# A change to a kernel

A Trainium2 kernel in raw Bass. Each change is traced through the code before it is run; then its result is given, and at the end why.

## The inputs

From the reference program:

~~~python
kernel_name = 'mk_gnn_resnorm_d4_gnn_r32_29bca6'
~~~

The reference program's inputs, by name, type and shape:

~~~text
x: float32 [3125, 128]
src: int32 [100000]
dst: int32 [100000]
edge_attr_32: float32 [100000, 32]
edge_attr_64: float32 [100000, 64]
edge_weight: float32 [100000]
L0_gnn_msg_w1: float32 [320, 128]
L0_gnn_msg_b1: float32 [128]
L0_gnn_ln1_g: float32 [128]
L0_gnn_ln1_b: float32 [128]
L0_gnn_msg_w2: float32 [128, 128]
L0_gnn_msg_b2: float32 [128]
L0_gnn_upd_w1: float32 [256, 128]
L0_gnn_upd_b1: float32 [128]
L0_gnn_ln2_g: float32 [128]
L0_gnn_ln2_b: float32 [128]
L0_gnn_upd_w2: float32 [128, 128]
L0_gnn_upd_b2: float32 [128]
L1_gnn_beta: float32 [1]
L1_gnn_eps: float32 [1]
L2_gnn_W1: float32 [160, 256]
L2_gnn_b1: float32 [256]
L2_gnn_g1: float32 [256]
L2_gnn_be1: float32 [256]
L2_gnn_W2: float32 [256, 128]
L2_gnn_b2: float32 [128]
L2_gnn_Wu: float32 [256, 128]
L2_gnn_bu: float32 [128]
L2_gnn_gu: float32 [128]
L2_gnn_beu: float32 [128]
L3_gnn_W: float32 [128, 256]
L3_gnn_b: float32 [128]
~~~

## The kernel

This version passes the check below. Parts that the changes do not touch are left out, as marked.

~~~python
import concourse.bass as bass
from concourse import mybir
from contextlib import ExitStack
from dataclasses import dataclass
from typing import Callable
P = 128
N = 3125
NBLK = 25
NPAD = NBLK * P
DUMMY = NPAD - 1
E = 100000
NCH = 784
EP = NCH * P
CB = 4
C2 = 2 * CB
C4 = 4 * CB
NBAT = NCH // CB
NG = NBAT // 2
GE = 2 * CB * P
TR = NPAD + P
# ... lines 21 to 23 left out
MID = 1600
# ... lines 25 to 28 left out
MAGIC = float(0x5f3759df)
EPS = 1e-5
# ... lines 31 to 36 stand in the diff
I32 = mybir.dt.int32
ALU = mybir.AluOpType
ACT = mybir.ActivationFunctionType
AX = mybir.AxisListType.X
class Signal:
    def __init__(self, sems, first, each):
        self.sems, self.first, self.each = sems, first, each
    def of(self, b):
        return self.sems[b % len(self.sems)]
    def at(self, b):
        n = len(self.sems)
        return self.first[b % n] + self.each * (b // n + 1)
class Signals:
    def __init__(self, nc, ctx):
        self.nc, self.ctx, self.sems, self.count = nc, ctx, {}, {}
    def one(self, name):
        return self.ctx.enter_context(self.nc.semaphore(name))
    def take(self, name, turns, n=1, each=1):
# ... lines 55 to 63 left out
class Count:
    def __init__(self, sem):
        self.sem, self.n = sem, 0
    def up(self):
        self.n += 1
        return 1
class Halves:
    def __init__(self, e, own):
        self.e, self.own, self.done = e, own, [None, None]
    def start(self, h, sem, n):
        self.done[h] = (sem, n)
    def one(self, h, fn, says=None):
        if self.done[h]:
            self.e.wait_ge(*self.done[h])
        ins = fn(slice(*HALF[h]))
        if says is None:
            ins.then_inc(self.own.sem, self.own.up())
            self.done[h] = (self.own.sem, self.own.n)
        else:
            ins.then_inc(says.of(h), 1)
            self.done[h] = (says.of(h), says.at(h))
# ... lines 85 to 93 left out
        self.t, self.words, self.at, self.top = t, words, 0, words
    def reset(self):
        self.at, self.top = 0, self.words
# ... lines 97 to 99 left out
    def get(self, *shape, dt=F32):
        n = 1
        for s in shape:
            n *= s
        w = n if dt not in (BF16, F16) else (n + 1) // 2
        w = (w + 7) // 8 * 8
        assert self.at + w <= self.top, (self.at, w)
        v = self.t[:, self.at:self.at + w]
        self.at += w
        if dt != F32:
            v = v.bitcast(dt)
        v = v[:, 0:n]
        if len(shape) == 2:
            v = v.rearrange("p (a b) -> p a b", b=shape[1])
        if len(shape) == 3:
            v = v.rearrange("p (a b c) -> p a b c", b=shape[1], c=shape[2])
        return v
def row(v, n):
    return v.rearrange("(a n) -> a n", a=1).to_broadcast([P, n])
def grow(v, g):
    return row(v[g * GE:(g + 1) * GE], GE)
def bc(v, n=NBLK):
    return v.unsqueeze(1).to_broadcast([P, n, v.shape[1]])
def bf(v, f=P):
    return v.unsqueeze(2).to_broadcast([P, v.shape[1], f])
# ... lines 125 to 127 left out
    return bass.IndirectOffsetOnAxis(ap=ap, axis=0)
# ... lines 129 to 140 left out
def build(nc, A, out):
    with ExitStack() as ctx:
        S = Signals(nc, ctx)
        one, take = S.one, S.take
        def sb(name, shape, dt=F32):
            return ctx.enter_context(nc.sbuf_tensor(name, [P] + shape, dt))
# ... lines 147 to 149 left out
        arena = Arena(sb("arena", [AW]), AW)
        PS = ctx.enter_context(nc.psum_tensor("PS", [P, 4096], F32))
        def bank(i, n=512):
# ... lines 153 to 155 left out
        iotaf = sb("iotaf", [P])
        pcol = sb("pcol", [1])
# ... lines 158 to 165 left out
        loF = sb("loF", [NCH])
        hiF = sb("hiF", [NCH])
        idxG = sb("idxG", [NCH], I32)
        wcol = sb("wcol", [NG])
# ... lines 170 to 181 left out
        small = sb("small", [16, NBLK])
        W1ab = sb("W1ab", [2 * P])
        We = sb("We", [2 * P])
        cols = sb("cols", [8])
# ... lines 186 to 197 left out
        dH = dram("dH", (EP,), F16)
# ... lines 199 to 206 left out
        T0 = dram("T0", (TR, 2 * P))
# ... lines 208 to 217 left out
        own = Count(one("s_own"))
        s_meet = one("s_meet")
        met = [0]
        def new_stage():
# ... lines 222 to 224 left out
            def meet(e, says=None, said=False):
                if not said:
                    (e.drain() if says is None else says()).then_inc(s_meet, 1)
# ... lines 228 to 231 left out
        def center(e, w, n, parts, c, says=None):
            e.tensor_reduce(small[0:parts, 6, c:c + 1], w, AX, ALU.add).then_inc(own.sem, own.up())
            e.wait_ge(own.sem, own.n)
            e.tensor_scalar(small[0:parts, 7, c:c + 1], small[0:parts, 6, c:c + 1], 1.0 / n, None,
                            ALU.mult).then_inc(own.sem, own.up())
            e.wait_ge(own.sem, own.n)
            ins = e.tensor_scalar(w, w, small[0:parts, 7, c:c + 1], None, ALU.subtract)
            if says is None:
                ins.then_inc(own.sem, own.up())
                e.wait_ge(own.sem, own.n)
            else:
                ins.then_inc(says, 1)
# ... lines 244 to 256 left out
        s_const, s_samp, s_table, s_dF = [one(n) for n in ("s_const", "s_samp", "s_table", "s_dF")]
        early = {}
        def edge_lists():
# ... lines 260 to 280 left out
            d0B, rel, out_w = arena.get(NG), arena.get(NG, 8), arena.get(NG, 8)
# ... lines 282 to 301 left out
            ld_w, ld_first, ld_d, ld_m, st = [take(n, t, 1, 16) for n, t in (
# ... lines 303 to 305 left out
            by_pe = {n: k + 1 for k, n in enumerate(("total", "owp"))}
# ... lines 307 to 364 left out
            def sort_dve(e):
                col = keyI.bitcast(F32)
                e.wait_ge(counted.of(0), counted.at(NBLK - KD - 1))
                e.tensor_scalar(keyI, dI, 17, 0x40000000, ALU.logical_shift_left, ALU.bitwise_or
                                ).then_inc(f_own.sem, f_own.up())
# ... lines 370 to 374 left out
                for w in range(NW):
                    e.wait_ge(f_k, 16 * (w + 1))
                    with e.Fori(0, NCH) as j:
                        e.tensor_scalar(jk, keys, col[:, bass.ds(j, 1)], 0.0, ALU.is_lt, ALU.add,
                                        accum_out=rk[:, bass.ds(j, 1)]).then_inc(f_loop, 1)
# ... lines 380 to 392 left out
                for q in range(NQ):
# ... lines 394 to 396 left out
                    e.tensor_copy(O[q % 2][0:FW, :], PS[0:FW, 0:J * P]).then_inc(f_o.of(0), 1)
# ... lines 398 to 403 left out
                e.tensor_copy(dstF[:, 448:784], PS[:, 1536:1872]).then_inc(f_first.of(0), 1)
                e.wait_ge(f_col.of(0), f_col.at(1))
                e.tensor_copy(sampB, PS[:, 3072:3856]).then_inc(f_own.sem, f_own.up())
                e.wait_ge(f_own.sem, f_own.n)
                dve_count(e, range(NBLK), junk[0], f_own)
                e.tensor_scalar(small[:, 0, KD:NBLK], small[:, 0, KD:NBLK], 2.0, -float(NCH), ALU.mult, ALU.add
                                ).then_inc(f_own.sem, f_own.up())
                e.wait_ge(f_own.sem, f_own.n)
            def sort_pe(e):
# ... lines 413 to 429 left out
                e.matmul(PS[:, 3584:3856], onesF[0:1, :], dstF[0:1, 512:784], start=True, stop=True).then_inc(f_col.of(0), 1)
# ... lines 431 to 442 left out
            def sp(e):
# ... lines 444 to 449 left out
                e.dma_start(dI, per_edge(A["dst"][1:EP + 1])).then_inc(ld_d.of(0), 16)
                e.dma_start(dP, per_edge(A["dst"][0:EP])).then_inc(ld_d.of(0), 16)
# ... lines 452 to 459 stand in the diff
                e.dma_start(cols[:, 0:1], A["L0_gnn_ln1_g"].rearrange("(n a) -> n a", a=1)).then_inc(ld_m.of(0), 16)
# ... lines 461 to 467 stand in the diff
                e.dma_start(stored[:, a:b, :], big[:, a:b, :]).then_inc(s_table, 16)
# ... lines 469 to 478 left out
                e.dma_start(per_edge(dH), dHt).then_inc(st.of(0), 16)
# ... lines 480 to 482 left out
                e.wait_ge(st.of(0), st.at(5))
# ... lines 484 to 490 stand in the diff
                    e.wait_ge(ld_x.of(h), ld_x.at(h))
# ... lines 492 to 497 left out
                    if g == 7:
                        e.wait_ge(s_dve, by_dve["part"])
                        e.matmul(PS[:, 3584:3585], onesF[:, :], kt[:, 0:1], start=True, stop=True).then_inc(s_pe, 1)
# ... lines 501 to 503 left out
                e.matmul(PS[:, 4000:4001], onesF[:, :], small[:, 13, 0:1], start=True, stop=True).then_inc(s_pe, 1)
            def dve_count(e, blocks, out, done):
                for b in blocks:
                    e.tensor_scalar(out, sampB, nodeid[:, b:b + 1], 0.0, ALU.is_le, ALU.add,
                                    accum_out=small[:, 0, b:b + 1]).then_inc(done.sem, done.up())
                    e.wait_ge(done.sem, done.n)
            def dve(e):
# ... lines 511 to 517 stand in the diff
                e.tensor_copy(sampB, sampI).then_inc(s_dve, 1)
                e.wait_ge(s_dve, by_dve["first"])
                dve_count(e, range(5), junk[1], own)
                e.wait_ge(ld_d.of(0), ld_d.at(1))
                e.tensor_copy(dFt, dI)
                e.tensor_copy(dPf, dP).then_inc(own.sem, own.up())
                e.wait_ge(own.sem, own.n)
                e.tensor_tensor(kb, dPf, dFt, ALU.is_gt).then_inc(own.sem, own.up())
                e.wait_ge(own.sem, own.n)
                e.tensor_reduce(kt[:, 0:1], kb, AX, ALU.add).then_inc(s_dve, 1)
                dve_count(e, range(5, KD), junk[1], own)
                e.wait_ge(ld_m.of(0), ld_m.at(10))
# ... lines 530 to 537 stand in the diff
                e.tensor_scalar(dHt, dFt, -float(MID), None, ALU.add)
                e.tensor_scalar(wI, wI, beta[:, 0:1], None, ALU.mult).then_inc(s_dve, 1)
                e.tensor_tensor(kt, dFt, dPf, ALU.is_equal).then_inc(own.sem, own.up())
# ... lines 541 to 544 left out
                e.tensor_copy(d0B, sampB.rearrange("p (g c) -> p g c", c=8)[:, :, 0]).then_inc(own.sem, own.up())
                e.wait_ge(own.sem, own.n)
# ... lines 547 to 553 stand in the diff
                e.scalar_tensor_tensor(out=rl, in0=dstF, scalar=-float(DUMMY), in1=fl, op0=ALU.add,
                                       op1=ALU.mult).then_inc(s_dve, 1)
# ... lines 556 to 564 stand in the diff
                e.wait_ge(own.sem, own.n)
                e.tensor_copy(loF[:, :], loI)
                e.tensor_copy(hiF[:, :], hiI)
                e.tensor_scalar(eF[:, :], eF[:, :], beta[:, 0:1], None, ALU.mult)
                e.wait_ge(s_pe, by_pe["owp"])
                e.tensor_copy(flag[:, 0:1], PS[:, 4000:4001])
                e.wait_ge(counted.of(0), counted.at(NBLK - KD - 1))
                e.tensor_scalar(small[:, 2, 0:KD], small[:, 0, 0:KD], -1.0, 0.0, ALU.add, ALU.max)
                e.tensor_scalar(small[:, 2, KD:NBLK], small[:, 0, KD:NBLK], 0.5, float(NCH // 2 - 1), ALU.mult, ALU.add
                                ).then_inc(own.sem, own.up())
                e.wait_ge(own.sem, own.n)
                e.tensor_scalar(small[:, 2, KD:NBLK], small[:, 2, KD:NBLK], 0.0, None, ALU.max
                                ).then_inc(own.sem, own.up())
# ... lines 578 to 584 left out
            def act(e):
                e.wait_ge(s_dve, by_dve["first"])
# ... lines 587 to 591 left out
                    e.activation(flat(big)[:, b0 * 2 * P:(b0 + n) * 2 * P], bank(g % 7, n * 2 * P), ACT.Copy
                                 ).then_inc(te.of(0), 1)
# ... lines 594 to 599 stand in the diff
                e.iota(iotaf[:, :], [[1, P]], base=0, channel_multiplier=0,
                       allow_small_or_imprecise_dtypes=True).then_inc(s_const, 1)
                e.iota(pcol[:, :], [[0, 1]], base=NPAD, channel_multiplier=1,
# ... lines 603 to 609 stand in the diff
                                pattern=[[-1, P]], channel_multiplier=1).then_inc(s_const, 1)
                e.memset(zrow[:, :], 0.0).then_inc(s_const, 1)
                e.memset(onep[:, :], 0.0).then_inc(s_const, 1)
                e.memset(arena.t[:, AW - NPAD:AW], 0.0).then_inc(s_const, 1)
# ... lines 614 to 619 left out
        def edge_rows(e, n0, n, t, c0, sem):
            src = A["ea64T"] if n == 64 else A["ea32T"]
            with e.If(unsorted["sp"] > 0):
                e.dma_start(t, eTs[n0:n0 + n, c0:c0 + GE]).then_inc(sem, 16)
            with e.Else():
                e.dma_start(t, src[:, c0:c0 + GE]).then_inc(sem, 16)
        class Spread:
            def __init__(self, M, n):
                self.M, self.n = M, n
                self.by_pe = [M * j + M - 1 for j in range(n)]
                self.pick_of = {b: j for j, b in enumerate(self.by_pe)}
                self.by_pool = [b for b in range(NBAT) if b not in self.pick_of]
# ... lines 632 to 643 stand in the diff
            def of_group(self, g):
                for b in (2 * g, 2 * g + 1):
# ... lines 646 to 654 stand in the diff
                e.wait_ge(O_.of(0), O_.at(b))
                if s >= 2:
# ... lines 657 to 674 left out
            def dve_count(self, e, g):
# ... lines 676 to 684 stand in the diff
                    before = 14 * s + 4 * (q - 1) + 2 + h if q else 14 * (s - 1) + 12 + h
                    e.wait_ge(self.step.of(0), self.step.at(before))
                w = min(self.W2, self.ng * self.W - q * self.W2)
                for c in range(CB):
                    k = CB * self.by_pe[2 * s + h] + c
# ... lines 690 to 697 stand in the diff
                e.wait_ge(self.oh.of(0), self.oh.at(8 * s + j // 2 * 2 + h))
                if u < 2:
                    e.wait_ge(self.c3.of(0), self.c3.at(2 * s + h))
                if h == 0 and 7 * s + j >= 1:
                    e.wait_ge(self.flushed.of(0), self.flushed.at(7 * s + j - 1))
                for c in range(CB):
                    for k in range(3):
                        ins = e.matmul(self.acc, self.parts[s % 2][h][:, k, c * P:(c + 1) * P],
# ... lines 706 to 714 stand in the diff
                    e.wait_ge(zeroed.of(0), zeroed.at(2 * KT - 1))
                e.wait_ge(self.step.of(0), self.step.at(14 * s + 2 * j + 1))
                a = flat(accT)[:, j * self.W:(j + 1) * self.W]
                e.tensor_tensor(a, a, self.acc, ALU.add).then_inc(self.flushed.of(0), 1)
        def L0_edges():
            meet = new_stage()
            NR = 8
# ... lines 722 to 728 stand in the diff
            sR = [arena.get(GE, dt=F16) for _ in range(2)]
# ... lines 730 to 737 stand in the diff
            Ob, R2 = [r[:, 0:CB, :] for r in OR], [r[:, CB:C2, :] for r in OR]
            Sm = [arena.get(CB, P) for _ in range(6)]
            Vm = [arena.get(CB, P) for _ in range(2)]
            ja = arena.get(C2, P, dt=BF16)
# ... lines 742 to 749 left out
            cs = [arena.get(C2) for _ in range(4)]
            psL = PS[:, 3984:3984 + C2]
            two = [arena.get(CB, dt=I32) for _ in range(2)]
# ... lines 753 to 759 stand in the diff
            DX = arena.get(C2 + 1, NBLK)
            psC = PS[:, 0:1024]
            zz = bank(7, 50 * C2).rearrange("p (c t n) -> p c t n", t=2, n=NBLK)
            gs = take("gs", NBAT, NR, 16 * CB)
            gx = take("gx", NBAT, 1, 16 * C2)
            ld_e, ld_s, ld_w, ld_d = [take(n, NG, 2, 16) for n in ("le", "ls", "lw", "ld")]
            ld_k, ld_t = [take(n, NG, 2, c) for n, c in (("lk", 16), ("lt", 32))]
            so = take("so", NBAT, 2, 16)
            tab = take("tb", CB * len(pk.by_pool), KT, 16)
            ok, C, t_, S1, V, S2, S3, sq, ex, OTd, D, Da = [take(n, NBAT) for n in (
                "ok", "C", "t", "S1", "V", "S2", "S3", "sq", "ex", "OT", "D", "Da")]
# ... lines 771 to 773 left out
            A1, RHd, dm, DXd, mul, red = [take(n, k * NG) for n, k in (
# ... lines 775 to 781 stand in the diff
            sub = [xn[:, b, :] for b in range(NBLK)]
            def sp_rows(e, g):
                if g >= 2:
                    e.wait_ge(C.of(0), C.at(2 * g - 3))
                edge_rows(e, 0, 64, eT[g % 2][0:64, :], g * GE, ld_e.of(g))
                if g >= 2:
                    e.wait_ge(S1.of(0), S1.at(2 * g - 3))
# ... lines 789 to 798 stand in the diff
                e.dma_start(wR[g % 2], grow(wF, g)).then_inc(ld_w.of(g), 16)
            def sp_keep(e, g):
                if g >= 2:
                    e.wait_ge(scan.of(0), scan.at(2 * g - 3))
                e.dma_start(kR[g % 2], grow(keepR, g)).then_inc(ld_k.of(g), 16)
            def sp_node_counts(e):
                e.wait_ge(node.of(0), node.at(0))
                e.dma_start(ubR[0:1].rearrange("(a b) -> a b", a=1), onep[0:1, 0:1]).then_inc(s_ub, 16)
                with nc.allow_non_contiguous_dma(reason="3200 counts, once"):
                    e.dma_start(ubR[1:NPAD + 1].rearrange("(b p) -> p b", p=P), small[:, 4, :],
                                allow_slow_non_contiguous=True).then_inc(s_ub, 16)
            def sp_node_counts_back(e):
                e.wait_ge(s_ub, 32)
                with nc.allow_non_contiguous_dma(reason="3200 counts, once"):
                    e.dma_start(small[:, 5, :], ubR[0:NPAD].rearrange("(b p) -> p b", p=P),
                                allow_slow_non_contiguous=True).then_inc(s_ub, 16)
# ... lines 815 to 821 stand in the diff
                e.dma_start(H[b * CB * P:(b + 1) * CB * P, :].rearrange("(p c) f -> p c f", p=P), bc(zrow[:, 0:P], CB)
                            ).then_inc(st_none.of(0), 16)
            def sp_nodes_ahead(e):
# ... lines 825 to 832 left out
                for i, n in ((4, "L0_gnn_msg_b2"), (5, "L0_gnn_ln2_g"), (6, "L0_gnn_ln2_b")):
                    e.dma_start(cols[:, i:i + 1], A[n].rearrange("(n a) -> n a", a=1)).then_inc(st_none.of(0), 16)
# ... lines 835 to 885 left out
            def pe_C(e, b):
                g, h0 = b // 2, b % 2 * CB * P
                if b % 2 == 0:
                    e.wait_ge(ld_e.of(g), ld_e.at(g))
                    e.wait_ge(ld_t.of(g), ld_t.at(g))
                e.wait_ge(OTd.of(0), OTd.at(b))
# ... lines 892 to 901 stand in the diff
                for c in range(C2):
# ... lines 903 to 905 left out
            def pe_Z(e, g):
# ... lines 907 to 912 left out
                for c in range(C2):
                    ins = e.matmul(bank(7)[:, c * 50:(c + 1) * 50], OL[:, c, :],
                                   RH[:, c, :, :].rearrange("p a b -> p (a b)"), start=True, stop=True)
# ... lines 916 to 922 stand in the diff
                ins.then_inc(Z.of(0), 1)
# ... lines 924 to 929 left out
            def pe(e):
                meet(e)
                for i in range(NBAT + 10):
                    if 0 <= i - 6 < NBAT:
# ... lines 934 to 946 stand in the diff
                e.wait_ge(C.of(0), C.at(b))
                t = flat(Gs[b % NR])
                e.tensor_tensor(t, t, psC, ALU.add).then_inc(t_.of(0), 1)
            def dve_mul(e, b):
                g = b // 2
                ds, dsn = DS[g % 2], DS[(g + 1) % 2]
                e.wait_ge(DXd.of(0), DXd.at(g))
                e.tensor_tensor(ds[:, 0:C2, :], DX[:, 0:C2, :], zz[:, :, 1, :], ALU.mult)
                e.tensor_tensor(ds[:, C2, :], DX[:, C2, :], ds[:, C2, :], ALU.mult).then_inc(mul.of(0), 1)
                e.wait_ge(mul.of(0), mul.at(g))
                e.tensor_reduce(dsn[:, C2, :], ds.rearrange("p s n -> p n s"), AX, ALU.add).then_inc(red.of(0), 1)
            def dve_S1(e, b):
                g, h0 = b // 2, b % 2 * CB * P
# ... lines 960 to 973 left out
            def dve_dm(e, b):
                g = b // 2
                d, dn = DM[g % 2], DM[(g + 1) % 2]
                e.tensor_scalar(d[:, 0:C2, :], zz[:, :, 1, :], 0.5, -BIG, ALU.is_lt, ALU.mult).then_inc(dm.of(0), 1)
                e.wait_ge(dm.of(0), dm.at(4 * g))
                e.tensor_tensor(d[:, 0:C2, :], d[:, 0:C2, :], zz[:, :, 0, :], ALU.add).then_inc(dm.of(0), 1)
                e.wait_ge(dm.of(0), dm.at(4 * g + 1))
                e.tensor_reduce(dn[:, C2, :], d.rearrange("p s n -> p n s"), AX, ALU.max).then_inc(dm.of(0), 1)
                e.wait_ge(dm.of(0), dm.at(4 * g + 2))
                e.tensor_tensor(DX, d, bc(dn[:, C2, :], C2 + 1), ALU.subtract).then_inc(dm.of(0), 1)
# ... lines 984 to 993 left out
            def dve_S2(e, b):
                g, h0 = b // 2, b % 2 * CB * P
# ... lines 996 to 1002 left out
                for k in range(RS + 1):
                    if rooted and k >= 1:
                        dve_rs(e, b - 1, k)
                    if k % 3 == 0:
                        c = k // 3
                        ins = e.tensor_tensor_reduce(Vm[b % 2][:, c, :], Vm[b % 2][:, c, :],
                                                     wR[g % 2][:, h0 + c * P:h0 + (c + 1) * P], 1.0, -BIG,
# ... lines 1010 to 1013 left out
                if b in pk.turn_of:
                    e.scalar_tensor_tensor(out=mF[b % 2], in0=cn[b % 8], scalar=float(EP) / MASK,
                                           in1=srcF[:, CB * b:CB * b + CB], op0=ALU.mult, op1=ALU.add)
                e.tensor_scalar(mm[b % 4], mg[g % 4][:, o:o + CB], -1.0, None, ALU.mult).then_inc(S3.of(0), 1)
            def dve_D(e, b):
                g, o = b // 2, b % 2 * C2
                e.wait_ge(rs.of(0), rs.at(g * (RS + 1) + RS))
                t = Gs[b % NR].rearrange("p c (h f) -> p (c h) f", h=2)
                for k in range(C2 - ND):
                    ins = e.tensor_scalar(t[:, k, :], t[:, k, :], rst[g % 3][:, o + k:o + k + 1], None, ALU.mult)
                ins.then_inc(D.of(0), 1)
            def dve_A(e, b):
# ... lines 1026 to 1048 stand in the diff
                e.tensor_scalar(iA[b % 10], mF[b % 2], float((P - 1) * EP + MID), pcol[:, 0:1], ALU.add, ALU.min).then_inc(S4.of(0), 1)
            def dve_OT(e, b):
# ... lines 1051 to 1058 stand in the diff
                if b % 2 == 0:
# ... lines 1060 to 1062 left out
                e.tensor_tensor_scan(s1[b % 2], kR[g % 2][:, h0:h0 + CB * P], r1,
                                     s1[(b - 1) % 2][:, CB * P - 1:CB * P] if b else 0.0, ALU.mult, ALU.add
                                     ).then_inc(scan.of(0), 1)
            def dve_tools(e):
                for k in range(pk.W2 // P):
                    e.tensor_scalar(pk.iota[:, k * P:(k + 1) * P], iotaf[:, :], float(k * P), None, ALU.add)
# ... lines 1069 to 1075 left out
            def dve_ends(e):
                e.wait_ge(sub_at.of(0), sub_at.at(1))
                e.scalar_tensor_tensor(out=small[:, 4, :], in0=small[:, 2, :], scalar=float(P), in1=small[:, 3, :],
                                       op0=ALU.mult, op1=ALU.add).then_inc(own.sem, own.up())
                e.wait_ge(own.sem, own.n)
                at, hi, lo = [small[:, k, :].bitcast(I32) for k in (5, 6, 7)]
                e.tensor_scalar(at, small[:, 4, :], -1.0, 0.0, ALU.add, ALU.max).then_inc(own.sem, own.up())
# ... lines 1083 to 1086 left out
                e.tensor_scalar(at, at, 7, CB - 1, ALU.logical_shift_right, ALU.bitwise_and
                                ).then_inc(own.sem, own.up())
                e.wait_ge(own.sem, own.n)
                e.tensor_tensor(hi, hi, lo, ALU.bitwise_or).then_inc(own.sem, own.up())
# ... lines 1091 to 1093 left out
            def dve_degrees(e):
                e.wait_ge(s_ub, 48)
                e.tensor_tensor(deg[:, :], small[:, 4, :], small[:, 5, :], ALU.subtract)
                e.tensor_scalar(small[:, 6, :], endI[:, :], -float(EP), None, ALU.add).then_inc(own.sem, own.up())
                e.wait_ge(own.sem, own.n)
                e.tensor_scalar(has[:, :], deg[:, :], 0.5, None, ALU.is_gt).then_inc(own.sem, own.up())
                e.wait_ge(own.sem, own.n)
                e.tensor_tensor(small[:, 6, :], small[:, 6, :], has[:, :], ALU.mult).then_inc(own.sem, own.up())
                e.wait_ge(own.sem, own.n)
                e.tensor_scalar(endI[:, :], small[:, 6, :], float(EP), None, ALU.add)
            def dve(e):
                meet(e)
                e.memset(DM[0][:, C2, :], -BIG)
# ... lines 1107 to 1114 stand in the diff
                    if i == 10:
# ... lines 1116 to 1121 left out
                        dve_degrees(e)
                    if 0 <= i - 3 < NBAT:
# ... lines 1124 to 1130 stand in the diff
                        dve_later(e, (i - 6) // 2)
                    if 0 <= i - 7 < NBAT and (i - 7) % 2:
# ... lines 1133 to 1140 stand in the diff
                    if 0 <= i - 5 < NBAT:
                        dve_D(e, i - 5)
# ... lines 1143 to 1146 left out
                    if 0 <= i - 1 < NBAT:
# ... lines 1148 to 1154 stand in the diff
                e.tensor_copy(Sx[:, :], DS[NG % 2][:, C2, :])
            def act_X(e, b):
# ... lines 1157 to 1185 left out
            def act_O(e, b):
# ... lines 1187 to 1191 left out
                e.activation(flat(OR[b % 2]), PS[:, 2048:3072], ACT.Copy).then_inc(O_.of(0), 1)
# ... lines 1193 to 1247 left out
            def pool_outside(e, b, some):
                halves = T0.rearrange("r (h f) -> (r h) f", f=P)
                with e.If(some > 0):
                    for h in range(2):
                        e.tensor_scalar(two[h], idxG[:, CB * b:CB * b + CB], 2.0, float(1 - h), ALU.mult, ALU.add
                                        ).then_inc(s_two, 1)
                    e.wait_ge(gs.of(b), gs.at(b))
                    e.wait_ge(s_two, 2 * b + 2)
# ... lines 1256 to 1273 left out
            def pool(e):
# ... lines 1275 to 1287 left out
                for i in range(NAH, NBAT + 9):
                    if i == 9:
                        e.wait_ge(st_zero.of(0), st_zero.at(2 * KT - 1))
# ... lines 1291 to 1303 left out
        def gather_ends(e, ends, H, dst, first=0):
# ... lines 1305 to 1318 left out
            def of(self, h):
                return self.half[h].of(0)
            def at(self, h):
                a, b = HALF[h]
                return self.half[h].at(b - a - 1)
# ... lines 1324 to 1341 left out
            def of(self, h):
                return self.sig.of(self.u)
            def at(self, h):
                return self.sig.at(self.u)
# ... lines 1346 to 1367 left out
        def dve_counted(e, base, count):
# ... lines 1369 to 1371 left out
            ins.then_inc(own.sem, own.up())
            e.wait_ge(own.sem, own.n)
        def L0_nodes_L1_table():
            meet = new_stage()
            accT = arena.end(NBLK, P)
# ... lines 1377 to 1545 left out
        def scan_dve(e, b, nh, src, s, kR, ld_k, scan, B, op0, op1, init):
            g, h0, n = b // 2, (b % 2) * CB * P, len(s)
# ... lines 1548 to 1567 left out
        class Picks:
# ... lines 1569 to 1611 left out
            def dve_onehot(self, e, i):
                j, s = self.turn(i - self.lag)
                if j is None:
                    return
                if s == 0:
                    e.wait_ge(self.spread.of(0), self.spread.at(j))
                    if j >= 2:
                        e.wait_ge(self.picked.of(0), self.picked.at(j - 2))
                for n in self.blocks(s):
                    if n in self.on_dve:
                        e.tensor_scalar(self.OH[j % 2][:, n, :], self.sB[j % len(self.sB)], nodeid[:, n:n + 1], None,
                                        ALU.is_equal).then_inc(self.oh.of(0), 1)
# ... lines 1624 to 1641 left out
        def L1_edges():
# ... lines 1643 to 1645 left out
            NC = 4
# ... lines 1647 to 1653 left out
            by_pool, by_pe, turn_of = pk.by_pool, pk.by_pe, pk.turn_of
# ... lines 1655 to 1662 left out
            eq, er = [arena.get(256) for _ in range(NC)], [arena.get(256) for _ in range(NC)]
# ... lines 1664 to 1673 left out
            cutA, cutD, summed, first = take("sq", 2), take("t", 2), take("C", 2 * pk.n), take("r", pk.n)
# ... lines 1675 to 1952 left out
        def L2_edges():
# ... lines 1954 to 1961 left out
            eT = [arena.get(GE, dt=BF16) for _ in range(3)]
# ... lines 1963 to 1971 left out
            psC = PS[:, 0:1024]
# ... lines 1973 to 1976 left out
            C, t_, sq, D, T, r_, W, scan, B, O_ = [take(n, NBAT) for n in (
# ... lines 1978 to 2017 left out
            def pe_C(e, b):
                g, h0 = b // 2, (b % 2) * CB * P
# ... lines 2020 to 2254 left out
        def L3_edges():
# ... lines 2256 to 2262 left out
            by_pool, by_pe, turn_of = pk.by_pool, pk.by_pe, pk.turn_of
# ... lines 2264 to 2439 left out
def kernel(**inputs):
# ... lines 2441 to 2453 left out
    W = a.pop("L3_gnn_W")
# ... lines 2455 to 2460 left out
    feed, A = {}, {}
    for name, v in arrays.items():
        feed[f"in_{name}"] = np.ascontiguousarray(v)
        A[name] = nc.dram_tensor(f"in_{name}", v.shape, mybir.dt.from_np(v.dtype), kind="ExternalInput").ap()
# ... lines 2465 to 2468 left out
~~~

## The check

Each version is built for the chip and then run in the instruction-level simulator with its race detector on. The run must end, and the outputs must be finite and agree with the reference within bounds. A version can fail by a data race, a semaphore race, a deadlock, NaN or inf, wrong values, a read of memory that it has not written, or a refusal by the build. The simulator fills memory that was never written with NaN and refuses most reads of bytes that still belong to an earlier tile.

## Change 1, to the kernel above

~~~diff
--- before.py
+++ after.py
@@ -31,6 +31,7 @@
 RS = 11
 NOB = 8
 HALF = ((0, 16), (16, NBLK))
+WIN = 63
 F32 = mybir.dt.float32
 BF16 = mybir.dt.bfloat16
 F16 = mybir.dt.float16
@@ -452,8 +453,9 @@
                 e.dma_start(sI, per_edge(A["src"])).then_inc(ld_m.of(0), 16)
                 e.dma_start(wI, per_edge(A["edge_weight"])).then_inc(ld_m.of(0), 16)
                 e.dma_start(beta[:, :], row(A["L1_gnn_beta"], 1)).then_inc(ld_m.of(0), 16)
+                e.wait_ge(s_const, 1)
                 e.dma_start(We[0:64, 0:P], w1[2 * P:2 * P + 64, :]).then_inc(ld_m.of(0), 16)
-                e.dma_start(We[64:65, 0:P], A["L0_gnn_msg_b1"].rearrange("(a n) -> a n", a=1)).then_inc(ld_m.of(0), 16)
+                e.dma_start(We[127:128, 0:P], A["L0_gnn_msg_b1"].rearrange("(a n) -> a n", a=1)).then_inc(ld_m.of(0), 16)
                 e.dma_start(srcI[:, :], A["srcC"][:, :]).then_inc(ld_m.of(0), 16)
                 e.dma_start(dC, A["dstC"][:, :]).then_inc(ld_m.of(0), 16)
                 e.dma_start(eF[:, :], A["ewC"][:, :]).then_inc(ld_m.of(0), 16)
@@ -461,7 +463,7 @@
                 e.dma_start(cols[:, 1:2], A["L0_gnn_ln1_b"].rearrange("(n a) -> n a", a=1)).then_inc(ld_m.of(0), 16)
                 e.dma_start(epsc[:, :], row(A["L1_gnn_eps"], 1)).then_inc(ld_m.of(0), 16)
                 stored = T0[0:NPAD, :].rearrange("(b p) d -> p b d", p=P)
-                e.wait_ge(s_const, 10)
+                e.wait_ge(s_const, 11)
                 e.dma_start(T0[NPAD:TR, :].rearrange("p (a n) -> p a n", n=P), bc(zrow[:, 0:P], 2)).then_inc(s_table, 16)
                 a, b = HALF[0]
                 e.wait_ge(te.of(0), te.at(b // 2 - 1))
@@ -484,7 +486,7 @@
                 e.wait_ge(s_table, 48)
                 e.wait_ge(s_dF, 16)
             def pe(e):
-                e.wait_ge(s_const, 8)
+                e.wait_ge(s_const, 9)
                 e.wait_ge(s_dve, by_dve["w1"])
                 for g, (b, n) in enumerate(GT):
                     h = int(b >= HALF[0][1])
@@ -511,7 +513,7 @@
                 e.wait_ge(ld_w.of(0), ld_w.at(1))
                 center(e, W1ab[:, 0:P], P, P, 0)
                 center(e, W1ab[:, P:2 * P], P, P, 1, s_dve)
-                e.wait_ge(s_const, 8)
+                e.wait_ge(s_const, 9)
                 e.tensor_scalar(minus[:, :], nodeid[:, :], -1.0, None, ALU.mult)
                 e.tensor_scalar(half[:, :], nodeid[:, :], 0.5, None, ALU.add)
                 e.wait_ge(ld_first.of(0), ld_first.at(0))
@@ -530,8 +532,8 @@
                 e.tensor_copy(sFt, sI)
                 e.wait_ge(s_pe, by_pe["total"])
                 e.tensor_copy(flag[:, 1:2], PS[:, 3584:3585]).then_inc(s_dve, 1)
-                center(e, We[0:65, 0:P], P, 65, 2)
-                e.tensor_copy(We[0:65, P:2 * P], We[0:65, 0:P])
+                center(e, We[:, 0:P], P, P, 2)
+                e.tensor_copy(We[:, P:2 * P], We[:, 0:P])
                 with is_unsorted(e, "dve"):
                     sort_dve(e)
                 e.tensor_scalar(sHt, sFt, -float(MID), None, ALU.add)
@@ -547,7 +549,7 @@
                 e.tensor_tensor(rel, dstF.rearrange("p (g c) -> p g c", c=8), bf(d0B, 8), ALU.subtract
                                 ).then_inc(own.sem, own.up())
                 e.wait_ge(own.sem, own.n)
-                e.tensor_scalar(out_w, rel, float(P), None, ALU.is_ge).then_inc(own.sem, own.up())
+                e.tensor_scalar(out_w, rel, float(WIN), None, ALU.is_ge).then_inc(own.sem, own.up())
                 e.wait_ge(own.sem, own.n)
                 fl, rl = flat(out_w), flat(rel)
                 e.tensor_reduce(small[:, 13, 0:1], fl, AX, ALU.add)
@@ -556,9 +558,11 @@
                 e.wait_ge(s_dve, by_dve["ow"])
                 e.tensor_scalar(idxG[:, :], rl, float(DUMMY), None, ALU.add)
                 e.tensor_copy(d0I[:, :], d0B)
-                e.tensor_scalar(small[:, 12, 0:1], pcol[:, :], -float(NPAD), None, ALU.add).then_inc(own.sem, own.up())
-                e.wait_ge(own.sem, own.n)
-                e.tensor_scalar(wcol[:, :], d0B, small[:, 12, 0:1], -float(MID), ALU.add, ALU.add)
+                e.tensor_scalar(small[:, 12, 0:1], pcol[:, :], -float(NPAD + 64 + MID), None, ALU.add)
+                e.tensor_scalar(cols[:, 7:8], pcol[:, :], float(NPAD + 64 + WIN), None, ALU.is_lt
+                                ).then_inc(own.sem, own.up())
+                e.wait_ge(own.sem, own.n)
+                e.tensor_scalar(wcol[:, :], d0B, small[:, 12, 0:1], cols[:, 7:8], ALU.add, ALU.mult)
                 e.tensor_scalar(srcF[:, :], srcI[:, :], -float(MID), None, ALU.add)
                 e.tensor_scalar(loI, srcI[:, :], 127, None, ALU.bitwise_and)
                 e.tensor_scalar(hiI, srcI[:, :], 7, None, ALU.logical_shift_right).then_inc(own.sem, own.up())
@@ -594,6 +598,7 @@
                 for b in range(KD + len(early), NBLK):
                     act_count(e, b)
             def pool(e):
+                e.memset(We[:, :], 0.0).then_inc(s_const, 1)
                 e.memset(ident[:, :], 0.0).then_inc(s_const, 1)
                 e.memset(ltri[:, :], 1.0).then_inc(s_const, 1)
                 e.memset(onesF[:, :], 1.0).then_inc(s_const, 1)
@@ -603,7 +608,7 @@
                        allow_small_or_imprecise_dtypes=True).then_inc(s_const, 1)
                 e.iota(nodeid[:, :], [[P, NBLK]], base=0, channel_multiplier=1,
                        allow_small_or_imprecise_dtypes=True).then_inc(s_const, 1)
-                e.wait_ge(s_const, 6)
+                e.wait_ge(s_const, 7)
                 e.affine_select(out=ident[:, :], in_=ident[:, :], compare_op=ALU.not_equal, fill=1.0, base=0,
                                 pattern=[[-1, P]], channel_multiplier=1).then_inc(s_const, 1)
                 e.affine_select(out=ltri[:, :], in_=ltri[:, :], compare_op=ALU.is_ge, fill=0.0, base=0,
@@ -632,12 +637,12 @@
                 self.turn_of = {b: k for k, b in enumerate(self.by_pool)}
                 self.W, self.W2, self.ng = 448, 896, 7
                 self.first = 2 * M + 9
+                self.turns = [4 * M * k // 14 for k in range(14)]
                 n2 = n // 2
                 self.parts = [[arena.get(3, CB * P, dt=BF16) for _ in range(2)] for _ in range(2)]
                 self.OH = [arena.get(CB, self.W2, dt=BF16) for _ in range(2)]
                 self.iota = arena.get(self.W2, dt=F16)
                 self.rest = arena.get(CB * P)
-                self.hot = arena.get(CB, NBLK)
                 self.acc, self.psN = bank(6)[:, 0:self.W], PS[:, 4016:4016 + NBLK]
                 self.c1, self.r1, self.c2, self.c3 = [take(m, n) for m in ("c1", "r1", "c2", "c3")]
                 self.oh, self.step, self.flushed = take("oh", 8 * n2), take("sp", 14 * n2), take("fl", 7 * n2)
@@ -646,9 +651,11 @@
                     if b in self.pick_of:
                         return self.pick_of[b]
                 return None
-            def at(self, i):
-                s, u = divmod(i - self.first, 2 * self.M)
-                return (s, u) if 0 <= s < self.n // 2 and u < 14 else (None, None)
+            def at(self, t):
+                s, u = divmod(t - 2 * self.first, 4 * self.M)
+                if not 0 <= s < self.n // 2 or u not in self.turns:
+                    return None, None
+                return s, self.turns.index(u)
             def act_cut_1(self, e, b, R2, O_):
                 j = self.pick_of[b]
                 s = j // 2
@@ -676,9 +683,9 @@
                 j = self.of_group(g)
                 if j is not None:
                     e.tensor_tensor(outc[:, :], outc[:, :], self.psN, ALU.add)
-            def dve_onehot(self, e, i):
-                s, v = divmod(i + 1 - self.first, 2 * self.M)
-                if not 0 <= s < self.n // 2 or v >= 14 or v % 4 >= 2:
+            def dve_onehot(self, e, t):
+                s, v = self.at(t + 1)
+                if s is None or v % 4 >= 2:
                     return
                 q, h = v // 4, v % 4
                 if 4 * s + q >= 1:
@@ -690,8 +697,8 @@
                     ins = e.tensor_scalar(self.OH[h][:, c, 0:w], self.iota[:, 0:w], float(q * self.W2 - MID),
                                           srcF[:, k:k + 1], ALU.add, ALU.is_equal)
                 ins.then_inc(self.oh.of(0), 1)
-            def pe_step(self, e, i):
-                s, u = self.at(i)
+            def pe_step(self, e, t):
+                s, u = self.at(t)
                 if s is None:
                     return
                 j, h = u // 2, u % 2
@@ -706,9 +713,9 @@
                                        self.OH[h][:, c, j % 2 * self.W:(j % 2 + 1) * self.W],
                                        start=(h == 0 and c == 0 and k == 0), stop=(h == 1 and c == CB - 1 and k == 2))
                 ins.then_inc(self.step.of(0), 1)
-            def dve_flush(self, e, i, accT, zeroed):
-                s, v = divmod(i - 2 - self.first, 2 * self.M)
-                if not 0 <= s < self.n // 2 or v % 2 or v >= 14:
+            def dve_flush(self, e, t, accT, zeroed):
+                s, v = self.at(t - 1)
+                if s is None or v % 2 == 0:
                     return
                 j = v // 2
                 if s == 0 and j == 0:
@@ -722,7 +729,7 @@
             ND = 3
             NAH = 4
             accT = arena.end(NBLK, P)
-            pk = Spread(7, 26)
+            pk = Spread(5, 36)
             ahead = arena.end(NAH * CB, 2 * P)
             Gs = [ahead[:, CB * k:CB * k + CB, :] for k in range(NAH)] + [arena.get(CB, 2 * P) for _ in range(NR - NAH)]
             eT = [arena.get(GE) for _ in range(2)]
@@ -730,8 +737,7 @@
             wR = [arena.get(GE) for _ in range(2)]
             dR = [arena.get(GE, dt=F16) for _ in range(2)]
             kR = [arena.get(GE, dt=BF16) for _ in range(2)]
-            Tw = [arena.get(2 * P) for _ in range(2)]
-            OT = [arena.get(CB * P) for _ in range(2)]
+            Wt = [arena.get(2 * P) for _ in range(2)]
             r1, r2 = bank(2), [arena.get(CB, P) for _ in range(2)]
             s1 = [arena.get(CB * P) for _ in range(2)]
             OR = [arena.get(C2, P) for _ in range(2)]
@@ -753,7 +759,10 @@
             mg = [arena.get(C2) for _ in range(4)]
             sg = [arena.get(C2) for _ in range(4)]
             OL = arena.get(C2, P)
-            fst, first = arena.get(C2), arena.get(C2, 2)
+            fst = arena.get(C2)
+            first = PS[:, 3992:3992 + 2 * C2].rearrange("p (c t) -> p c t", t=2)
+            iotaP, iotaS = PS[:, 3520:3584].bitcast(BF16), arena.get(P // 2)
+            eq = arena.get(C2, NBLK)
             RH = arena.get(C2, 2, NBLK)
             DM = [arena.get(C2 + 1, NBLK) for _ in range(2)]
             DS = [arena.get(C2 + 1, NBLK) for _ in range(2)]
@@ -775,7 +784,7 @@
                 ("A1", 2), ("RH", 1), ("dm", 4), ("DX", 1), ("mul", 1), ("red", 1))]
             rs = take("rs", NG * (RS + 1))
             s_ub = one("s_ub")
-            s_two = one("s_two")
+            s_two, s_wt, s_iota = one("s_two"), one("s_wt"), one("s_iota")
             st_zero, st_none = take("stT", 2 * KT, 1, 16), take("n_x", 14 + 3 * ZB, 1, 16)
             node, sub_at, ld_sub = take("foldP", 1), take("foldA", 2), [take("ends0", 8, 1, 16), take("ends1", 17, 1, 16)]
             sampB = flat(xn[:, :, :])[:, 0:NCH]
@@ -789,10 +798,13 @@
                 e.dma_start(sR[g % 2], grow(sH, g)).then_inc(ld_s.of(g), 16)
                 if g >= 2:
                     e.wait_ge(OTd.of(0), OTd.at(2 * g - 3))
-                e.dma_start(dR[g % 2], grow(dH, g)).then_inc(ld_d.of(g), 16)
+                e.dma_start(dR[g % 2][64:P, :], dH[g * GE:(g + 1) * GE].rearrange("(a n) -> a n", a=1).to_broadcast([64, GE])
+                            ).then_inc(ld_d.of(g), 16)
+                if g < 2:
+                    e.wait_ge(s_wt, 1)
                 v = e.value_load(d0I[0:1, g:g + 1], min_val=0, max_val=NPAD - 1)
-                e.dma_start(Tw[g % 2][:, 0:P], T0[bass.ds(v, P), P:2 * P]).then_inc(ld_t.of(g), 16)
-                e.dma_start(Tw[g % 2][:, P:2 * P], T0[bass.ds(v, P), 0:P]).then_inc(ld_t.of(g), 16)
+                e.dma_start(Wt[g % 2][64:64 + WIN, 0:P], T0[bass.ds(v, WIN), P:2 * P]).then_inc(ld_t.of(g), 16)
+                e.dma_start(Wt[g % 2][64:64 + WIN, P:2 * P], T0[bass.ds(v, WIN), 0:P]).then_inc(ld_t.of(g), 16)
             def sp_weights(e, g):
                 if g >= 2:
                     e.wait_ge(S2.of(0), S2.at(2 * g - 3))
@@ -815,7 +827,7 @@
             def sp_table(e, k):
                 own_rows = tabs[k].rearrange("(p r) c -> p (r c)", p=P)
                 w = TR // P * XW
-                e.wait_ge(s_const, 11)
+                e.wait_ge(s_const, 12)
                 e.dma_start(own_rows[:, 0:NPAD], flat(accT)).then_inc(st_zero.of(0), 16)
                 e.dma_start(own_rows[:, NPAD:w], flat(accT)[:, 0:w - NPAD]).then_inc(st_zero.of(0), 16)
             def sp_zero_rows(e, H, b):
@@ -892,10 +904,8 @@
                 if b >= 1:
                     e.wait_ge(t_.of(0), t_.at(b - 1))
                 for c in range(CB):
-                    e.matmul(psC[:, c * 2 * P:(c + 1) * 2 * P], eT[g % 2][0:65, h0 + c * P:h0 + (c + 1) * P],
-                             We[0:65, :], start=True, stop=False)
-                    ins = e.matmul(psC[:, c * 2 * P:(c + 1) * 2 * P], OT[b % 2][:, c * P:(c + 1) * P], Tw[g % 2],
-                                   start=False, stop=True)
+                    ins = e.matmul(psC[:, c * 2 * P:(c + 1) * 2 * P], eT[g % 2][:, h0 + c * P:h0 + (c + 1) * P], Wt[g % 2],
+                                   start=True, stop=True)
                 ins.then_inc(C.of(0), 1)
             def pe_later(e, g):
                 e.wait_ge(S1.of(0), S1.at(2 * g + 1))
@@ -916,7 +926,7 @@
                 j = pk.of_group(g)
                 if j is not None:
                     for c in range(CB):
-                        ins = e.matmul(pk.psN, OL[:, pk.by_pe[j] % 2 * CB + c, :], pk.hot[:, c, :], start=(c == 0),
+                        ins = e.matmul(pk.psN, OL[:, pk.by_pe[j] % 2 * CB + c, :], eq[:, pk.by_pe[j] % 2 * CB + c, :], start=(c == 0),
                                        stop=(c == CB - 1))
                 if g + 1 < NG:
                     ins = pe_later(e, g + 1)
@@ -934,13 +944,14 @@
                         pe_T(e, i - 6)
                     if 0 <= i - 7 < NBAT:
                         pe_B(e, i - 7)
+                    pk.pe_step(e, 2 * i)
                     if 0 <= i - 2 < NBAT:
                         pe_C(e, i - 2)
                     if 0 <= i - 5 < NBAT + 2 and i % 2:
                         pe_Z(e, (i - 7) // 2)
                     if i - 7 in pk.turn_of:
                         pe_SS(e, i - 7)
-                    pk.pe_step(e, i)
+                    pk.pe_step(e, 2 * i + 1)
             def dve_t(e, b):
                 e.wait_ge(gs.of(b), gs.at(b))
                 e.wait_ge(ok.of(0), ok.at(b))
@@ -1026,23 +1037,17 @@
                 g = b // 2
                 e.wait_ge(later.of(0), later.at(g))
                 e.tensor_scalar(fst, cs[g % 4], 1.5, None, ALU.is_lt).then_inc(A1.of(0), 1)
-                for c in range(C2):
-                    k = C2 * g + c
-                    e.tensor_scalar(OL[:, c, :], iotaf[:, :], loF[:, k:k + 1], None, ALU.is_equal)
+                if g == 0:
+                    e.wait_ge(s_iota, 1)
+                e.tensor_tensor(eq, bc(iotaP[:, 0:NBLK], C2), bf(hiF[:, C2 * g:C2 * g + C2], NBLK), ALU.is_equal)
+                e.tensor_tensor(OL, bc(iotaP, C2), bf(loF[:, C2 * g:C2 * g + C2], P), ALU.is_equal)
                 e.wait_ge(A1.of(0), A1.at(2 * g))
                 e.wait_ge(ex.of(0), ex.at(b))
                 e.tensor_tensor(first[:, :, 0], fst, mg[g % 4], ALU.mult)
                 e.tensor_tensor(first[:, :, 1], fst, sg[g % 4], ALU.mult).then_inc(A1.of(0), 1)
                 e.wait_ge(A1.of(0), A1.at(2 * g + 1))
-                for c in range(C2):
-                    k = C2 * g + c
-                    ins = e.scalar_tensor_tensor(out=RH[:, c, :, :], in0=bc(iotaf[:, 0:NBLK], 2), scalar=hiF[:, k:k + 1],
-                                                 in1=bf(first[:, c, :], NBLK), op0=ALU.is_equal, op1=ALU.mult)
-                j = pk.of_group(g)
-                if j is not None:
-                    for c in range(CB):
-                        k = CB * pk.by_pe[j] + c
-                        ins = e.tensor_scalar(pk.hot[:, c, :], iotaf[:, 0:NBLK], hiF[:, k:k + 1], None, ALU.is_equal)
+                ins = e.tensor_tensor(RH, eq.unsqueeze(2).to_broadcast([P, C2, 2, NBLK]),
+                                      first.unsqueeze(3).to_broadcast([P, C2, 2, NBLK]), ALU.mult)
                 ins.then_inc(RHd.of(0), 1)
             def dve_S4(e, b):
                 e.wait_ge(S3.of(0), S3.at(b))
@@ -1051,8 +1056,10 @@
                 g, h0 = b // 2, b % 2 * CB * P
                 if b % 2 == 0:
                     e.wait_ge(ld_d.of(g), ld_d.at(g))
-                e.tensor_scalar(OT[b % 2], dR[g % 2][:, h0:h0 + CB * P], wcol[:, g:g + 1], None, ALU.is_equal
-                                ).then_inc(OTd.of(0), 1)
+                if b >= 4:
+                    e.wait_ge(C.of(0), C.at(b - 4))
+                e.tensor_scalar(eT[g % 2][64:P, h0:h0 + CB * P], dR[g % 2][64:P, h0:h0 + CB * P], cols[64:P, 7:8],
+                                wcol[64:P, g:g + 1], ALU.mult, ALU.is_equal).then_inc(OTd.of(0), 1)
             def dve_scan(e, b):
                 g, h0 = b // 2, b % 2 * CB * P
                 e.wait_ge(r_.of(0), r_.at(b))
@@ -1107,8 +1114,12 @@
                 e.memset(DS[0][:, C2, :], 0.0)
                 for x2 in X2:
                     e.memset(x2[:, :, P:XW], 0.0)
-                for t in eT:
-                    e.memset(t[64:65, :], 1.0)
+                for t in Wt:
+                    ins = e.tensor_copy(t, We[:, :])
+                ins.then_inc(s_wt, 1)
+                e.tensor_copy(iotaS.bitcast(BF16), iotaf[:, :]).then_inc(own.sem, own.up())
+                e.wait_ge(own.sem, own.n)
+                e.tensor_copy(PS[:, 3520:3584], iotaS).then_inc(s_iota, 1)
                 for i in range(NBAT + 11):
                     if i == 8:
                         dve_tools(e)
@@ -1124,7 +1135,7 @@
                         dve_t(e, i - 3)
                     if 0 <= i - 8 < NBAT and i % 2:
                         dve_mul(e, i - 8)
-                    pk.dve_flush(e, i, accT, st_zero)
+                    pk.dve_flush(e, 2 * i, accT, st_zero)
                     if 0 <= i - 2 < NBAT:
                         dve_S1(e, i - 2)
                     if 0 <= i - 6 < NBAT + 2 and i % 2 == 0:
@@ -1133,8 +1144,10 @@
                         dve_dm(e, i - 7)
                         pk.dve_count(e, (i - 7) // 2)
                     pk.dve_cut_3(e, i - 9)
+                    pk.dve_onehot(e, 2 * i)
                     if 0 <= i - 3 < NBAT:
                         dve_S2(e, i - 3)
+                    pk.dve_flush(e, 2 * i + 1, accT, st_zero)
                     if i - 4 == NBAT - 1:
                         for j in range(RS + 1):
                             dve_rs(e, i - 4, j)
@@ -1148,7 +1161,7 @@
                         dve_OT(e, i - 1)
                     if 0 <= i - 6 < NBAT:
                         dve_scan(e, i - 6)
-                    pk.dve_onehot(e, i)
+                    pk.dve_onehot(e, 2 * i + 1)
                     pk.dve_cut_r(e, i - 8, R2)
                 e.wait_ge(red.of(0), red.at(NG - 1))
                 e.tensor_copy(Mx[:, :], DM[NG % 2][:, C2, :])
~~~

### Trace

1. The hunks in order.
- `WIN = 63`.
- Stage-0 `sp`: `wait_ge(s_const, 1)`; bias row goes to `We[127:128]`.
- `s_const` waits 10→11, 8→9 (twice), 6→7, 11→12; new first Pool `memset(We)`.
- `center` and copy of `We` on 128 partitions.
- `out_w` threshold `WIN`; `small[:,12]`, `cols[:,7:8]`, `wcol` recomputed.
- `Spread`: `turns`, half-step index `t`, `hot` removed; `Spread(5, 36)`.
- `Tw`, `OT` replaced by `Wt`; `first` at PS 3992..4007; `iotaP` at PS 3520..3583 as BF16; `iotaS`, `eq` new.
- `s_wt`, `s_iota` new.
- `sp_rows`: `dR[64:P]`, `Wt[64:127]`.
- `pe_C`: one matmul per `c`; `pe_Z` reads `eq`; `pe_step` twice a trip.
- `dve_A`: broadcast `tensor_tensor`; `dve_OT` writes `eT[64:P]`.
- DVE prologue fills `Wt`, `iotaS`, `iotaP`; flush and onehot twice a trip.

2. `s_const`. Printed increments: memset `We`, `ident`, `ltri`, `onesF` (4), three iotas (7), two `affine_select` (9), `zrow` (10), `onep` (11), arena end (12). Each old wait moves up by one and names the same instruction. `wait_ge(s_const, 1)` puts the two `We` DMAs after the memset. `ld_m` still has 11 DMAs, matching `ld_m.at(10)`. Rows 64..126 of `We` are zeros, and `center` leaves them zero. Columns P..2P are written by the memset and then by the DVE copy; the order runs through `s_const`, the DMAs and `ld_m`.

3. The window arithmetic. `pcol[p] = 3200 + p`. `small[:,12] = p - 64 - 1600`. `cols[:,7] = 1` for `p < 127`, 0 for `p = 127`. So `wcol = d0 + p - 1664` on rows 64..126 and 0 on row 127. `dve_OT` compares `dR*cols7` with `wcol`, and `dR = dst - 1600`: row `p` is 1 where `dst = d0 + (p - 64)`, offsets 0..62; row 127 gives `0 == 0`, a row of ones, against the bias in `Wt[127]`. Offsets of 63 or more are flagged by `is_ge WIN`. Both pointer scalars are fp32 and start at partition 64, like input and output. `|dR| <= 1600` is exact in F16. Both pointer scalars of `wcol` come before one increment on `own`, which is waited on. Other printed writers of `cols` use columns 0, 1, 4, 5, 6.

4. `Wt` and `eT`. The prologue copies `We` to both `Wt` and raises `s_wt`; `sp_rows` waits on it for `g < 2` before overwriting rows 64..126. For `g >= 2`, `C.at(2g-3)` at the top of `sp_rows` covers the PE read of the last user. `ld_t` still takes two DMAs, 32 a turn. `dve_OT(b)` overwrites `eT[g%2][64:P, h0:]`, last read by `pe_C(b-4)`: same parity of `g`, same `h0`; the new `C.at(b-4)` wait closes it. `pe_C` waits on `ld_e`, `ld_t`, `OTd.at(b)`. Rows 0..63 come from the DMA, 64..127 from DVE; all 128 are written. Each matmul writes 256 columns with start and stop.

5. The `Spread` schedule. `first = 19`, period 20, `turns = [0,1,2,4,5,7,8,10,11,12,14,15,17,18]`, 14 distinct values. PE step `u` runs at `t = 38 + 20s + turns[u]`. `dve_onehot` makes `v` in {0,1,4,5,8,9,12,13} at `t = step time - 1`: 8 a round, as `take("oh", 8*n2)` has. `dve_flush` runs one half-step after odd `v`: 7 a round. For `s = 0`, relative times: onehot `v=4` at 4 waits on step 2 (time 2); `v=5` at 6 waits on step 3 (time 4); `v=8` at 10 on step 6 (8); `v=13` at 17 on step 11 (15). Step 2 (time 2) waits on flush 0, issued at time 2 on DVE, after `dve_mul` in the same trip. Last round `s = 17`: step 13 at `t = 396`, trip 198; flush at 397, trip 198; both loops run past 205. `by_pe` ends at 179 < 196. Round `s` needs `c3` of batch `10s+9`, cut at trip `10s+18`; step 1 is in trip `10s+19`. Each wait points at earlier or same-trip work. A cycle through unprinted waits cannot be examined.

6. `iotaP` as operand. The write is an fp32 `tensor_copy` of 64 words into PS 3520..3583; the BF16 view is only read. The Trainium skill, "PSUM — Partial Sum Buffer", allows reads of any dtype at element alignment and at most one PSUM tensor input per VectorE instruction; `eq`, `OL` and `RH` each have one. Values 0..127 are exact in BF16, and the packed pairs are normal finite fp32 numbers (word 0 is 0x3F800000). `s_iota` orders the write before the first read. The writes to `first` are fp32 with step 2, legal. `eq` is read by `RH` after two waits on `A1` raised by later DVE instructions, and `RHd` comes after `eq` and `OL`.

7. Which bank holds `iotaP`? 3520/512 = 6.9: bank 6 (3072..3583). `self.acc = bank(6)[:, 0:448]` is 3072..3519. The columns are disjoint, so the data of `iotaP` survives `start=True`, which clears bits only. But the same page states that two engines on one bank and quadrant collide even at disjoint columns. PE writes bank 6 in every `pe_step`; DVE now reads it in every `dve_A`. Is `dve_A(g)` ordered against the step matmuls? Its printed waits are `later`, `A1`, `ex`, `s_iota`. The `iotaP` reads follow `later.at(g)`, which follows `Z`-trip work on PE (`pe_later(g)` inside `pe_Z(g-1)`). `pe_Z` runs on odd `i`, and `pe_step(2i+1)` follows it in that trip, then `pe_step(2i+2)`. These wait only on `oh`, `c3` and `flushed`. First case: step 1 at `t = 39`, trip 19, right after `pe_Z(6)`, which `later` for group 7 follows. Step 1 waits on `oh.at(1)`, made by `dve_onehot(38)` in DVE trip 19, and on `c3`; with `h = 1` it has no `flushed` wait.

8. Could DVE waits close it? `pe_Z(7)` is in trip 21, so `dve_A` of group 7 lies between PE trips 19 and 21. The line that calls `dve_A` is left out. If it runs in DVE trip 20 before `dve_flush(40)`, nothing has waited on step 1, and the read meets step 1's 12 matmuls. If it runs after that flush, the flush releases step 2 at `t = 40`, and step 2 writes bank 6 with no DVE wait on it until onehot `v=4` at `t = 42` (trip 21); step 3 then follows at `t = 42`. With 14 steps in 10 trips and `dve_A` every second trip, some step is in flight at the read in either placement. The old DVE access to bank 6, `dve_flush`, is fenced by `step` and `flushed` on both sides; the new read has no such pair.

9. `first` sits in bank 7, between `psL` (3984..3991) and the flag and `psN` columns; `psN` starts at 4016. The DVE write and read follow `later.at(g)` and precede `RHd`. The waits of `pe_Z` are left out, as are other PE users of bank 7. Arena space shrinks by `OT` (4 KiB), `hot` and the old `first`, and grows by about 1 KiB.

10. Weighing. Counts, values and operands hold. The unordered pair is the DVE read of `iotaP` against the PE writes of `acc` in bank 6, possible from round 0, trip 19 onward, and repeated each round. The bytes are disjoint, so the finding rests on the bank rule. The forecast is a PSUM bank conflict, reported as a data race.

Verdict before the run: it fails with a data race (chance of passing: 42 in 100).

### Result

The version failed with a data race.

~~~text
PsumBankConflict: PSUM bank conflict (core 0): DVE READ(PS) and the earlier PE WRITE(PS) both use PSUM bank 6, partitions 0-31, and nothing orders them: the earlier instruction is PE instruction #539 and engine DVE is only synchronized with PE instructions through #511.
Prior Instruction I-10408 :  PE Matmult out=[dt.float32@PS_set+3072:[[4096, 128], [1, 448]]] in=[dt.bfloat16@arena_set+9280:[[82480, 128], [1, 448]], dt.bfloat16@arena_set+1408:[[82480, 128], [1, 128]]] start_tensor_calc=False stop_tensor_calc=False tile_size=(128, 128) tile_position=(0, 0)  update:S[sp0]++1
Current Instruction I-41270 : DVE TensorTensor out=[dt.float32@arena_set+31208:[[41240, 128], [1, 200]]] in=[dt.bfloat16@PS_set+7040:[[8192, 128], [0, 8], [1, 25]], dt.float32@hiF_set+56:[[784, 128], [1, 8], [0, 25]]] op=AluOpType.is_equal 
~~~

## Trying a fix

Steps 7 and 8 found it. The current instruction is the `eq` compare of group 7 (`hiF` offset 56), reading `iotaP` at BF16 offset 7040, word 3520; PE #539 writes `acc` at 3072. Both are bank 6. SBUF placement removes the pair.

~~~diff
--- before.py
+++ after.py
@@ -762,5 +762,5 @@
             fst = arena.get(C2)
             first = PS[:, 3992:3992 + 2 * C2].rearrange("p (c t) -> p c t", t=2)
-            iotaP, iotaS = PS[:, 3520:3584].bitcast(BF16), arena.get(P // 2)
+            iotaP = arena.get(P, dt=BF16)
             eq = arena.get(C2, NBLK)
             RH = arena.get(C2, 2, NBLK)
@@ -1118,7 +1118,5 @@
                     ins = e.tensor_copy(t, We[:, :])
                 ins.then_inc(s_wt, 1)
-                e.tensor_copy(iotaS.bitcast(BF16), iotaf[:, :]).then_inc(own.sem, own.up())
-                e.wait_ge(own.sem, own.n)
-                e.tensor_copy(PS[:, 3520:3584], iotaS).then_inc(s_iota, 1)
+                e.tensor_copy(iotaP, iotaf[:, :]).then_inc(s_iota, 1)
                 for i in range(NBAT + 11):
                     if i == 8:
~~~

`eq` and `OL` then read only SBUF, both inputs from partition 0, so bank 6 keeps `acc` and its fenced flush. The arena still takes 64 words, and `s_iota` still rises once. `first` in bank 7 was written for groups before 7 without complaint. What remains is risk in the half-step schedule: the run stopped in round 0, so a deadlock or second race through left-out waits could still appear. Chance of passing: 77 in 100.

The patched version passed the check.

The run confirms that `iotaP` in bank 6 was what broke the check; the patched version was not run on a chip. This cures the fault, since those reads leave PSUM. It gives up the change's PSUM copy, so `eq` and `OL` now have two SBUF tensor inputs. Another place, not tried, is `pe_step` and `dve_A`: waits both ways that keep the `acc` matmuls apart from the `iotaP` reads.

## Why change 1 failed

The deciding rule is in the Trainium skill, "PSUM — Partial Sum Buffer": two engines that access one bank and quadrant at the same time collide, even at disjoint columns. The kernel before the change also uses `acc` from both engines, but there `dve_flush` waits on `step`, and `pe_step` waits on `flushed`.

By that skill page a chip is harmed when the two overlap: error status 1004 and wrong read data (not run on a chip).

The trace in hindsight. Steps 7 and 8 decided it; the result likely picks step 8's second placement, with step 2 as the write. False words:
- Step 5, "both loops run past 205": PE's last trip is 205.
- Step 5, flush 0 "after `dve_mul` in the same trip": `t = 40` is trip 20, and `dve_mul` is called only on odd `i`.
- Step 6, "two waits on `A1` raised by later DVE instructions": only the second; `fst` precedes `eq`.
- Step 7, "right after `pe_Z(6)`": `pe_SS(12)`, where batch 12 is in `pk.turn_of`, is called between `pe_Z(6)` and step 1.
- Step 8, "no DVE wait on it until onehot `v=4`": `dve_t(18)`, earlier in trip 21, waits on `C.at(18)`, raised after step 2.
- Step 9, `first` "between `psL`" and the flag: column 4000 lies inside 3992..4007.

What `later` follows (step 7) and where `dve_A` is called (step 8) rested on left-out lines. Step 9 left the other users of bank 7 open; the patched version keeps `first` there and passed the check.

To carry over. When a change moves a VectorE or ScalarE operand into spare PSUM columns, work out its bank and quadrants and find, for every access of another engine to the same bank and quadrant, the wait or chain of waits that orders it against each new read or write. Disjoint columns of one bank and quadrant do not protect.
